# A change to a kernel

A Trainium2 kernel in raw Bass. Each change is traced through the code before it is run; then its result is given, and at the end why.

## The inputs

From the reference program:

~~~python
kernel_name = 'mk_conv_preact_d4_conv_nchw64_r2_196aa5'
~~~

The reference program's inputs, by name, type and shape:

~~~text
x: float32 [4, 32, 64, 64]
L0_conv_W: float32 [1, 1, 9216, 16]
L0_conv_pw: float32 [16, 32, 1, 1]
L0_conv_pb: float32 [16]
L0_conv_cw: float32 [16, 16, 3, 3]
L0_conv_cb: float32 [16]
L1_conv_weights: float32 [32, 32, 9]
L1_conv_tap_offsets: float32 [9, 2]
L2_conv_gk1: float32 [4, 16, 32, 4, 4]
L2_conv_gk2: float32 [4, 1, 16, 1, 1]
L2_conv_w1: float32 [4, 32, 32, 3, 3]
L2_conv_b1: float32 [4, 32]
L2_conv_gamma1: float32 [4, 32]
L2_conv_beta1: float32 [4, 32]
L2_conv_w2: float32 [4, 32, 32, 3, 3]
L2_conv_b2: float32 [4, 32]
L2_conv_gamma2: float32 [4, 32]
L2_conv_beta2: float32 [4, 32]
L3_conv_w1: float32 [10, 32, 32, 3, 3]
L3_conv_w2: float32 [10, 32, 32, 3, 3]
L3_conv_alpha: float32 [10]
L3_conv_bn1_gamma: float32 [32]
L3_conv_bn1_beta: float32 [32]
L3_conv_bn1_mean: float32 [32]
L3_conv_bn1_var: float32 [32]
L3_conv_bn2_gamma: float32 [32]
L3_conv_bn2_beta: float32 [32]
L3_conv_bn2_mean: float32 [32]
L3_conv_bn2_var: float32 [32]
~~~

## The kernel

This version passes the check below. Parts that the changes do not touch are left out, as marked.

~~~python
from contextlib import ExitStack
import concourse.bass as bass
from concourse import mybir
F32 = mybir.dt.float32
F32R = mybir.dt.float32r
I32 = mybir.dt.int32
ALU = mybir.AluOpType
ACT = mybir.ActivationFunctionType
AX = mybir.AxisListType
B, C, H, W = 4, 32, 64, 64
P = B * C
PIX = H * W
# ... lines 13 to 18 stand in the diff
CH = 512
NCH = PIX // CH
CR = CH // W
EPS = 1e-5
NT = H * PW // P
STRIP_T = 5
SL = STRIP_T * P
S0 = SL + 2 * PW
TIT = 2 * STRIP_T
STEPS = NT // TIT
REST = NT - STEPS * TIT
NDMA = 21
# ... lines 31 to 37 stand in the diff
FAR = H + 1
FROWS = 2 * FAR + H + 1
# ... lines 40 to 59 stand in the diff
        cursor = [nc.sbuf_base]
        def sb(name, shape, dt=F32, at=None):
            size = 4
            for n in shape[1:]:
                size *= n
            size = -(-size // 32) * 32
            if at is None:
                at = -(-cursor[0] // 32) * 32
                cursor[0] = at + size
            return nc.alloc_sbuf_tensor_at(name, shape, dt, offset=at), at, at + size
        def sem(name):
            return ctx.enter_context(nc.semaphore(name))
        X = sb("X", [P, PIX])[0]
        U, u_at, _ = sb("U", [P, PIX])
        IMG, img_at, _ = sb("IMG", [P, PH * PW])
        PAR = sb("PAR", [P, NPAR])[0]
        ST = sb("ST", [P, NCH, 6])[0]
        MV = sb("MV", [P, 2])[0]
# ... lines 78 to 84 stand in the diff
        CX = sb("CX", [P, TAPS])[0]
        XG = sb("XG", [P, 1])[0]
        CT = sb("CT", [P, TAPS])[0]
        OFF = sb("OFF", [P, 4, 2 * TAPS])[0]
        OFI = sb("OFI", [P, 2 * TAPS], I32)[0]
        FARN = sb("FARN", [P, 1], I32)[0]
# ... lines 91 to 101 stand in the diff
        HI = sb("HI", [P, PH * PW], F32R)[0]
        LO = sb("LO", [P, PH * PW], F32R)[0]
        P1 = sb("P1", [P, PH * PW])[0]
# ... lines 105 to 108 left out
        WB = sb("WB", [P, 3, CH], F32R)[0]
        WC = sb("WC", [96, CH], F32R)[0]
        PT, pt_at, _ = sb("PT", [P, 4 * CH + 64])
# ... lines 112 to 135 stand in the diff
        Q2 = sb("Q2", [P, 8, NE])[0]
        NA = sb("NA", [P, NE, 3])[0]
        AS = sb("AS", [P, 3])[0]
        OT = [sb(f"OT{i}", [P, CH])[0] for i in range(4)]
# ... lines 140 to 146 left out
        ps = [ctx.enter_context(nc.psum_tensor(f"ps{i}", [P, CH], F32)) for i in range(8)]
        x_in = [sem(f"x_in{i}") for i in range(4)]
        w_pw, w_cw, w_main, w_par, w_l1, w_l2, w_l3 = (sem(f"w_{n}") for n in ("pw", "cw", "main", "par", "l1", "l2", "l3"))
# ... lines 150 to 155 stand in the diff
        var_ready = sem("var_ready")
        rstd_ready = sem("rstd_ready")
        coef_ready = sem("coef_ready")
# ... lines 159 to 176 left out
        x1_done = sem("x1_done")
        image_by_vector = sem("image_by_vector")
        image_by_scalar = sem("image_by_scalar")
        stack_pads_zeroed = sem("stack_pads_zeroed")
        stack1_by_vector = sem("stack1_by_vector")
        stack1_by_scalar = sem("stack1_by_scalar")
        stack1_by_dma = [sem(f"stack1_by_dma{i}") for i in range(2)]
        conv1_done = sem("conv1_done")
        x2_done = sem("x2_done")
        norm2_done = sem("norm2_done")
        masked_conv1_done = sem("masked_conv1_done")
        bn1_ready = sem("bn1_ready")
        masked_conv2_done = sem("masked_conv2_done")
        bn_input_ready = sem("bn_input_ready")
# ... lines 191 to 208 stand in the diff
        z_sum_added = sem("z_sum_added")
        max_sum_done = sem("max_sum_done")
        minus_z_ready = sem("minus_z_ready")
        z_row6_done = sem("z_row6_done")
        conv4_done = sem("conv4_done")
        affine4_done = sem("affine4_done")
        out_rows_done = sem("out_rows_done")
        x3_shifted = sem("x3_shifted")
        out_written = [sem(f"out_written{i}") for i in range(4)]
        stats1_done = sem("stats1_done")
        averaged = sem("averaged")
        block0_in_sbuf = sem("block0_in_sbuf")
# ... lines 221 to 228 left out
        def rows(ap, r, n, c=1, w=W):
            return ap[:, r * PW:(r + n) * PW].rearrange("p (r c) -> p r c", c=PW)[:, :, c:c + w]
        def para_rows(q, h):
            return PARA[:, 16 * q * PW:16 * (q + 1) * PW].rearrange("p (r h c) -> p r h c", h=2, c=PW)[:, :, h, 0:W]
        def pw_bank(k):
# ... lines 234 to 244 stand in the diff
            for i in range(4):
                sp.dma_start(X[:, i * 1024:(i + 1) * 1024], x[:, i * 1024:(i + 1) * 1024]).then_inc(x_in[i], 16)
            sp.dma_start(PAR[:, :], par).then_inc(w_par, 16)
            sp.wait_ge(zeroed, Z_DIAG)
            for b in range(B):
                sp.dma_start(PWB[32 * b:32 * b + 32, :, b, :], pw).then_inc(w_pw, 16)
            for b in range(B):
                lo, up = slice(16 * b, 16 * b + 16), slice(64 + 16 * b, 80 + 16 * b)
                for p, slot, h, dy in ((lo, 0, 0, 0), (up, 0, 0, 1), (up, 0, 1, 0), (lo, 3, 0, 2), (lo, 3, 1, 1), (up, 3, 1, 2)):
                    sp.dma_start(CWB[p, slot:slot + 3, h, b, :], cw[:, dy, :, :]).then_inc(w_cw, 16)
# ... lines 255 to 274 left out
            def repeat_hi(half, n, count):
                m = n + 2 * PW
                sp.wait_ge(strip_hi[half], 16 * 12 * count)
                sp.dma_start(LS[half][0:96, :, 0:m].bitcast(F32), HS[half][0:96, :, 0:m].bitcast(F32)).then_inc(strip_ready[half], 16)
            for half in range(2):
                sp.wait_ge(hi_done, half + 2)
                stack_hi(half, half, SL)
                sp.wait_ge(lo_done, half + 2)
                stack_lo(half, half, SL)
                if half:
                    sp.wait_ge(lo_done, NCH)
# ... lines 286 to 296 stand in the diff
                for half in range(2):
                    s = 2 * it + half
                    sp.wait_ge(tile_done, (2 * it + half - 1) * B * STRIP_T)
# ... lines 300 to 303 left out
            sp.wait_ge(tile_done, (2 * STEPS - 1) * B * STRIP_T)
# ... lines 305 to 308 left out
            def copy_rows(img, groups, r0, r1, ready):
                n = (r1 - r0 - 1) * PW + W
                for b in range(B):
                    for g in range(groups):
                        a = r0 * PW
                        sp.dma_start(SK[32 * g:32 * g + 32, b, a:a + n], img[32 * b:32 * b + 32, a + g:a + g + n]).then_inc(ready, 16)
            sp.wait_ge(zeroed, Z_IMAGE)
            sp.wait_ge(image_by_vector, 2)
            sp.wait_ge(image_by_scalar, 2)
            copy_rows(IMG, 4, 19, 43, stack1_by_dma[0])
# ... lines 319 to 336 stand in the diff
        def _(gp):
            n = [0]
            def step(ins):
                n[0] += 1
                ins.then_inc(pool_step, 1)
                gp.wait_ge(pool_step, n[0])
            gp.memset(PWB[:, :, :, :], 0.0).then_inc(zeroed, 1)
            gp.memset(CWB[:, :, :, :], 0.0).then_inc(zeroed, 1)
            gp.memset(P1[:, :], 0.0).then_inc(zeroed, 1)
            gp.memset(PARA[:, :].rearrange("p (r c) -> p r c", c=PW)[:, :, W:PW], 0.0).then_inc(para_pads, 1)
            def clear_border(m):
                gp.memset(m[:, 0:PW + 1].bitcast(F32), 0.0).then_inc(zeroed, 1)
                gp.memset(m[:, PW + W + 1:(H + 1) * PW + W + 1].bitcast(F32).rearrange("p (r c) -> p r c", c=PW)[:, :, 0:PW - W], 0.0).then_inc(zeroed, 1)
                gp.memset(m[:, (H + 1) * PW + 1:PH * PW].bitcast(F32), 0.0).then_inc(zeroed, 1)
            clear_border(HI)
            clear_border(LO)
            gp.memset(MHALF[:, :], -0.5).then_inc(zeroed, 1)
# ... lines 354 to 361 stand in the diff
                gp.tensor_tensor(RS[:, :], VE[:, :], MHALF[:, 0:1], ALU.pow).then_inc(rstd_ready, 1)
                gp.wait_ge(rstd_ready, k)
            rstd(1)
            for k in range(NCH):
                gp.wait_ge(hi_done, k + 1)
                gp.tensor_tensor(rows(LO, 1 + k * CR, CR), U[:, k * CH:(k + 1) * CH].rearrange("p (r c) -> p r c", c=W),
                                 rows(HI, 1 + k * CR, CR).bitcast(F32), ALU.subtract).then_inc(lo_done, 1)
            step(gp.memset(AVG[:, :, :], 0.0))
            for b in range(B):
                step(gp.affine_select(out=AVG[:, :, :], in_=AVG[:, :, :], compare_op=ALU.not_equal, fill=1.0 / B,
                                      base=-32 * b, pattern=[[0, B], [-1, C]], channel_multiplier=1))
# ... lines 373 to 420 left out
            for y in range(4):
                step(gp.tensor_tensor(WT[:, :, :], W1R[:, :, :], CO[:, y:y + 1, :].broadcast_to([P, C, TAPS]), ALU.mult))
                for k in range(1, TAPS):
# ... lines 424 to 435 stand in the diff
                step(gp.tensor_tensor(sc, sc, MHALF[:, 0:1], ALU.pow))
                step(gp.tensor_tensor(sc, sc, PAR[:, g:g + 1], ALU.mult))
# ... lines 438 to 444 stand in the diff
                gp.memset(sk[:, :, :, 0:1], 0.0).then_inc(stack_pads_zeroed, 1)
                gp.memset(sk[:, :, :, W - last:W], 0.0).then_inc(stack_pads_zeroed, 1)
            gp.wait_ge(tile_done, 132)
            clear_pads(2)
            clear_border(IMG)
            gp.wait_ge(zeroed, Z_IMAGE)
            rstd(2)
            gp.wait_ge(far_known, 1)
# ... lines 453 to 479 stand in the diff
                gp.tensor_tensor(T2[e][:, 0:6 * W], U[:, 0:6 * W], Z[:, e, 0:6 * W], ALU.add)
                gp.tensor_tensor(T2[e][:, 6 * W:7 * W], U[:, (H - 1) * W:PIX], Z[:, e, 7 * W:8 * W], ALU.add).then_inc(first_rows_added, 1)
            xp = X[:, (H - 1 - PROWS) * W:(H - 1) * W].rearrange("p (r c) -> p r c", c=W)[:, :, 1:W - 1]
            for e in range(NE):
# ... lines 484 to 486 left out
                gp.tensor_tensor(xp, xp, RR[e % 2][:, :].rearrange("p (r c) -> p r c", c=W - 2), ALU.add).then_inc(pool_rows_added, 1)
            rstd(4)
        @block.scalar
        def _(act):
# ... lines 491 to 497 left out
            for k in range(NCH):
                act.wait_ge(pw_conv_done, k + 1)
                act.activation(rows(P1[0:64, :], 1 + k * CR, CR), pw_bank(k)[0:64, :].rearrange("p (r c) -> p r c", c=W), ACT.Relu,
                               bias=PAR[0:64, PB:PB + 1]).then_inc(p1_lower_done, 1)
                if k + 2 < NCH:
                    hi(k + 2)
            for q in range(4):
                act.wait_ge(para_conv_done, q + 1)
                act.activation(para_rows(q, 0), ps[4 + q % 2][0:64, :].rearrange("p (r c) -> p r c", c=W), ACT.Identity,
                               bias=PAR[0:64, CB:CB + 1]).then_inc(para_even_done, 1)
            with act.Fori(0, STEPS) as it:
                for pair in range(STRIP_T):
                    act.wait_ge(sums_transposed, it * TIT + 2 * pair + 2)
                    act.activation(P1[:, bass.ds(it * 2 * SL + pair * 2 * P, 2 * P)], pair_bank(pair), ACT.Copy).then_inc(block0_in_sbuf, 1)
            for pair in range(2):
                g = STEPS * TIT + 2 * pair
                n = min(2, NT - g)
                act.wait_ge(sums_transposed, g + n)
                act.activation(P1[:, g * P:(g + n) * P], pair_bank(pair)[:, 0:n * P], ACT.Copy).then_inc(block0_in_sbuf, 1)
# ... lines 517 to 527 stand in the diff
                        ins = norm(SK[32 * g:32 * g + 32, b, (1 + r0) * PW:(1 + r1) * PW].rearrange("p (r c) -> p r c", c=PW)[:, :, col0:col0 + width],
                                   r0, r1, slice(32 * b, 32 * b + 32), pixel0, pixel0 + width)
# ... lines 530 to 552 stand in the diff
                act.activation(Z[:, e, :], ps[e][:, :], ACT.Identity, bias=Q2[:, 6, e:e + 1], scale=Q2[:, 5, e:e + 1]).then_inc(z_done, 1)
            act.wait_ge(minus_z_ready, 1)
            up = U[:, (H - 1 - PROWS) * W:(H - 1) * W].rearrange("p (r c) -> p r c", c=W)[:, :, 1:W - 1]
            for e in range(NE):
                if e >= 2:
                    act.wait_ge(pool_rows_added, e - 1)
                act.activation(RR[e % 2][:, :].rearrange("p (r c) -> p r c", c=W - 2), up, ACT.Relu, bias=Z6[:, e, 1:2]).then_inc(pool_relu_done, 1)
            act.wait_ge(max_sum_done, 1)
            xe = X[:, 6 * W:(H - 1) * W].rearrange("p (r c) -> p r c", c=W)
            act.activation(xe[:, :, 0:1], xe[:, :, 0:1], ACT.Identity, bias=AS[:, 0:1]).then_inc(z_sum_added, 1)
            act.activation(xe[:, :, W - 1:W], xe[:, :, W - 1:W], ACT.Identity, bias=AS[:, 2:3]).then_inc(z_sum_added, 1)
            for i, (r0, r1) in enumerate(PARTS):
# ... lines 565 to 581 stand in the diff
            for k in range(NCH):
                pe.wait_ge(norm0_done, k + 1)
# ... lines 584 to 586 left out
                pe.matmul(pw_bank(k)[:, :], PWB[:, :, :, :], U[:, k * CH:(k + 1) * CH], start=True, stop=True).then_inc(pw_conv_done, 1)
            pe.wait_ge(w_cw, 16 * 6 * B)
            for q in range(4):
                pe.wait_ge(p1_lower_done, min(2 * q + 3, NCH))
# ... lines 591 to 610 left out
            def tile(half, t, b):
                px = lambda s, off, k=P: s[half][0:k, b, off + t * P:off + (t + 1) * P]
                for dy in range(3):
                    pe.matmul(ps[b][:, :], px(HS, dy * PW), WA[:, dy, :], start=(dy == 0), stop=False)
                    pe.matmul(ps[b][:, :], px(LS, dy * PW), WB[:, dy, :], start=False, stop=False)
                pe.matmul(ps[b][:, :], px(TS, 0, 96), WC[:, :], start=False, stop=True).then_inc(tile_done, 1)
# ... lines 617 to 646 left out
            def conv(k, wt, slots, done):
                for y in range(slots):
                    for b in range(B):
                        ins = pe.matmul(ps[k % 4][32 * b:32 * b + 32, :], wt(y), rows(SK[:, b, :], k * CR + y, CR, 0),
                                        start=(y == 0), stop=(y == slots - 1))
                ins.then_inc(done, 1)
            def engine_rows(k, ev, ea):
                if k < 2:
                    pe.wait_ge(ev, k + 1)
                    pe.wait_ge(ea, k + 1)
            pe.wait_ge(far_known, 1)
            far = pe.value_load(FARN[0:1, 0:1], min_val=0, max_val=1)
            with pe.If(far > 0):
                with pe.Fori(0, TAPS) as tap:
                    with pe.Fori(0, NCH) as k:
                        pe.wait_ge(far_window, tap * NCH + k + 1)
# ... lines 663 to 666 left out
            for k in range(NCH):
                engine_rows(k, stack1_by_vector, stack1_by_scalar)
                if k in (2, 5):
                    pe.wait_ge(stack1_by_dma[k // 5], 16 * 16)
# ... lines 671 to 709 stand in the diff
            def step(ins):
                n[0] += 1
                ins.then_inc(vector_step, 1)
                ve.wait_ge(vector_step, n[0])
            def coefs(k):
                step(ve.bn_aggr(MV[:, :], ST[:, :, :]))
                ve.tensor_scalar(VE[:, :], MV[:, 1:2], EPS, None, ALU.add).then_inc(var_ready, 1)
# ... lines 717 to 787 left out
            finish_chunk(NCH - 1)
            ve.wait_ge(stats1_done, NCH)
# ... lines 790 to 799 stand in the diff
                        ins = norm(SK[32 * g:32 * g + 32, b, (1 + r0) * PW:(1 + r1) * PW].rearrange("p (r c) -> p r c", c=PW)[:, :, col0:col0 + width],
                                   r0, r1, slice(32 * b, 32 * b + 32), pixel0, pixel0 + width)
# ... lines 802 to 811 stand in the diff
            ve.wait_ge(image_by_scalar, 3)
            ve.wait_ge(far_known, 1)
            far = ve.value_load(FARN[0:1, 0:1], min_val=0, max_val=1)
            with ve.If(far > 0):
                ve.memset(FE[:, :], 0.0).then_inc(far_image, 1)
                ve.memset(FS[:, :, :], 0.0).then_inc(far_image, 1)
                ve.memset(FB[:, :, :], 0.0).then_inc(far_image, 1)
                ve.wait_ge(far_image, 3)
                norm(rows(FE, FAR + 1, H), 0, H).then_inc(far_image, 1)
                ve.wait_ge(far_image, 4)
                with ve.Fori(0, TAPS) as tap:
                    row0 = ve.value_load(OFI[0:1, bass.ds(tap, 1)], min_val=0, max_val=2 * FAR)
                    col0 = ve.value_load(OFI[0:1, bass.ds(tap + TAPS, 1)], min_val=0, max_val=2 * FAR)
# ... lines 825 to 830 left out
                    with ve.Fori(0, NCH) as k:
# ... lines 832 to 838 left out
                        ve.tensor_tensor(xs, ps[7][:, :], xs, ALU.add).then_inc(far_added, 1)
                        ve.wait_ge(far_added, tap * NCH + k + 1)
                ve.memset(CX[:, :], 0.0).then_inc(far_over, 1)
            for k in range(NCH):
                ve.wait_ge(conv1_done, k + 1)
                xs = X[:, k * CH:(k + 1) * CH]
                ve.tensor_tensor(xs, ps[k % 4][:, :], xs, ALU.add).then_inc(x2_done, 1)
                ve.wait_ge(x2_done, k + 1)
                ins = ve.bn_stats(ST[:, k, :], xs)
# ... lines 848 to 862 stand in the diff
            ve.tensor_scalar(Q2[:, 7, 0:1], M2[:, 0, 1:2], EPS, None, ALU.add).then_inc(bn_input_ready, 1)
            step(ve.tensor_tensor(M2[:, 1, 0:1], M2[:, 0, 0:1], PAR[:, B1:B1 + 1], ALU.add))
            step(ve.tensor_tensor(M2[:, 1, 1:2], PAR[:, B1:B1 + 1], M2[:, 1, 0:1], ALU.subtract))
            ve.wait_ge(bn_power_done, 1)
            step(ve.tensor_tensor(Q2[:, 7, 2:3], Q2[:, 7, 1:2], PAR[:, G1:G1 + 1], ALU.mult))
# ... lines 868 to 884 stand in the diff
            step(ins)
            for i in (0, 2, 3, 5):
# ... lines 887 to 891 left out
            ve.tensor_copy(Q2[:, 0, :], M2[:, :, 0]).then_inc(bn_input_ready, 1)
# ... lines 893 to 941 left out
            ve.wait_ge(pool_rows_added, NE)
            for k in range(3, NCH):
# ... lines 944 to 962 stand in the diff
    from concourse.bass_utils import run_bass_kernel_spmd as run
    g = {k: np.asarray(v) for k, v in inputs.items()}
# ... lines 965 to 986 stand in the diff
    ins, args = {}, []
    for name, a in arrays.items():
# ... lines 989 to 994 left out
~~~

## The check

Each version is built for the chip and then run in the instruction-level simulator with its race detector on. The run must end, and the outputs must be finite and agree with the reference within bounds. A version can fail by a data race, a semaphore race, a deadlock, NaN or inf, wrong values, a read of memory that it has not written, or a refusal by the build. The simulator fills memory that was never written with NaN and refuses most reads of bytes that still belong to an earlier tile.

## Change 1, to the kernel above

~~~diff
--- before.py
+++ after.py
@@ -13,6 +13,7 @@
 E0 = 16
 NE = 4
 NM = 10
+MS = 3
 TAPS = 9
 PW = W + 2
 PH = 68
@@ -31,7 +32,10 @@
 CROWS = 8
 PROWS = 22
 REP = H - CROWS + 1
-QI = CROWS + 2
+HR = CROWS + 2
+CP_ROWS = 7
+QR = 16
+QROWS = QR + 2
 NIMG = PH * PW
 NPIX = B * PIX
 WIN = 3
@@ -40,20 +44,19 @@
 FCOLS = 2 * FAR + PW + 1
 Z_DIAG = 2
 Z_BORDER = Z_DIAG + 1 + 2 * 3 + 1
-Z_WEIGHT = Z_BORDER + 4
+Z_WEIGHT = Z_BORDER
 Z_IMAGE = Z_WEIGHT + 3
-Z_LATER = Z_IMAGE + 2
-Z_HIDDEN = Z_LATER + NE + 4
+Z_LATER = Z_IMAGE + 3
 SHARE4_V = [(b, g) for b in range(B) for g in range(4)][:10]
 SHARE4_A = [(b, g) for b in range(B) for g in range(4)][10:]
-SHARE3_V = [(b, g) for b in range(B) for g in range(3)][:8]
-SHARE3_A = [(b, g) for b in range(B) for g in range(3)][8:]
+IMG_V = 40
 PARTS = ((6, 24), (24, H - 1 - PROWS))
 def span(g):
     return max(g - 1, 0), max(1 - g, 0), W - abs(g - 1)
 PB, CB, B1, G1, BE1, B2, G2, BE2 = 0, 1, 2, 3, 4, 5, 9, 13
-N1G, N1B, N1M, N1V, N2G, N2B, N2M, N2V, AL, DY, DX = 17, 18, 19, 20, 21, 22, 23, 24, 25, 35, 44
-NPAR = 53
+N1G, N1B, N1M, N1V, N2G, N2B, N2M, N2V, AL, DY, DX = 17, 18, 19, 20, 21, 22, 23, 24, 25, 28, 37
+N1GR, N1VR = 46, 78
+NPAR = 110
 def build(nc, x, w0, pw, cw, w1, w2a, w2b, w3a, w3b, par, out):
     ctx = ExitStack()
     with ctx:
@@ -78,7 +81,7 @@
         VE = sb("VE", [P, 1])[0]
         RS = sb("RS", [P, 1])[0]
         NMR = sb("NMR", [P, 1])[0]
-        MHALF = sb("MHALF", [P, 4])[0]
+        MHALF = sb("MHALF", [P, C])[0]
         WE = sb("WE", [P, 4, C])[0]
         W1R = sb("W1R", [P, C, TAPS])[0]
         CO = sb("CO", [P, 4, TAPS])[0]
@@ -91,11 +94,9 @@
         FC = sb("FC", [P, 4, TAPS])[0]
         INS = sb("INS", [P, 2])[0]
         WT = sb("WT", [P, C, TAPS])[0]
-        W2A = sb("W2A", [P, 3, NE * C])[0]
-        W2B = sb("W2B", [P, NE, 3, C])[0]
-        W3A = sb("W3A", [P, 3 * C])[0]
-        W3B = sb("W3B", [P, 3 * C])[0]
+        SROW = sb("SROW", [P, C])[0]
         AVG = sb("AVG", [P, B, C])[0]
+        MIX = sb("MIX", [P, MS, B, C])[0]
         ID = sb("ID", [P, P])[0]
         S3 = sb("S3", [P, 8])[0]
         top = cursor[0]
@@ -112,24 +113,27 @@
         RA = sb("RA", [P, 3, CH], at=pt_at)[0]
         PWB = sb("PWB", [P, 2, B, E0])[0]
         CWB = sb("CWB", [P, 6, 2, B, E0])[0]
-        PARA, _, para_end = sb("PARA", [B * E0, H * PW])
+        PARA, para_at, _ = sb("PARA", [B * E0, H * PW])
+        WR3, _, wr3_end = sb("WR3", [P, MS, TAPS, C], at=para_at)
+        WR3B = sb("WR3B", [P, MS, TAPS, C], at=wr3_end)[0]
         PROD = [sb(f"PROD{i}", [P, CH])[0] for i in range(2)]
         RED = [sb(f"RED{i}", [P, P])[0] for i in range(2)]
-        WR3 = sb("WR3", [96, NM, 3 * C], at=para_end - NM * 3 * C * 4)[0]
-        WR3B = sb("WR3B", [96, NM, 3 * C], at=para_end - 2 * NM * 3 * C * 4)[0]
         assert cursor[0] <= nc.sbuf_usable_end, (cursor[0], nc.sbuf_usable_end)
         hi_end = cursor[0]
         cursor[0] = top
         SKF, _, skf_end = sb("SK", [P, B * NIMG])
         SK = SKF[:, :].rearrange("p (b n) -> p b n", b=B)
-        SH = SKF[:, 0:NE * B * QI * W].rearrange("p (e b n) -> p e b n", e=NE, b=B)
-        H1 = sb("H1", [P, B, CROWS * W])[0]
-        CS = sb("CS", [P, B, 7 * W])[0]
+        HP = sb("HP", [P, B, HR * PW])[0]
+        CP = sb("CP", [P, CP_ROWS * PW])[0]
+        HQ = sb("HQ", [P, B, QROWS * PW])[0]
         Z = sb("Z", [P, NE, CH])[0]
         Z6 = sb("Z6", [P, NE, W])[0]
         T2 = [sb(f"T2{i}", [P, CH])[0] for i in range(4)]
         RR = [sb(f"RR{i}", [P, PROWS * (W - 2)])[0] for i in range(2)]
-        IMG2 = sb("IMG2", [P, PH * PW])[0]
+        W2A = sb("W2A", [P, TAPS, NE * C])[0]
+        W2B = sb("W2B", [P, TAPS, C])[0]
+        W3A = sb("W3A", [P, TAPS, C])[0]
+        W3B = sb("W3B", [P, TAPS, C])[0]
         S1 = sb("S1", [P, 5, 6])[0]
         S2 = sb("S2", [P, NE, 3, 6])[0]
         M2 = sb("M2", [P, NE, 2])[0]
@@ -150,6 +154,9 @@
         zeroed = sem("zeroed")
         w0_split = sem("w0_split")
         w1_mixed = sem("w1_mixed")
+        mix_ready = sem("mix_ready")
+        w3_summed = sem("w3_summed")
+        w3_in_sbuf = sem("w3_in_sbuf")
         w3_mixed = sem("w3_mixed")
         pool_step = sem("pool_step")
         vector_step = sem("vector_step")
@@ -191,18 +198,14 @@
         bn_power_done = sem("bn_power_done")
         bn2_ready = sem("bn2_ready")
         z_done = sem("z_done")
-        stack3_by_vector = sem("stack3_by_vector")
-        stack3_by_scalar = sem("stack3_by_scalar")
-        stack3_by_dma = [sem(f"stack3_by_dma{i}") for i in range(2)]
         conv3_done = sem("conv3_done")
-        hidden3_done = sem("hidden3_done")
-        stack4_by_dma = [sem(f"stack4_by_dma{i}") for i in range(3)]
+        hidden3_by_vector = sem("hidden3_by_vector")
+        hidden3_by_scalar = sem("hidden3_by_scalar")
+        halo_by_vector = sem("halo_by_vector")
+        halo_by_scalar = sem("halo_by_scalar")
         compact_by_vector = sem("compact_by_vector")
-        compact_by_scalar = sem("compact_by_scalar")
         hidden_by_vector = sem("hidden_by_vector")
         hidden_by_scalar = sem("hidden_by_scalar")
-        hidden_stack_by_vector = sem("hidden_stack_by_vector")
-        hidden_stack_by_scalar = sem("hidden_stack_by_scalar")
         first_rows_added = sem("first_rows_added")
         pool_relu_done = sem("pool_relu_done")
         pool_rows_added = sem("pool_rows_added")
@@ -234,11 +237,12 @@
             return ps[(6, 7, 0, 1)[k % 4]]
         def pair_bank(pair):
             return ps[4 + pair % 4][:, 0:2 * P]
-        def hidden_copy(e, g):
-            pixel0, col0, width = span(g)
-            src = H1[32 * e:32 * e + 32, :, :].rearrange("p b (r c) -> p b r c", c=W)[:, :, :, pixel0:pixel0 + width]
-            dst = SH[32 * g:32 * g + 32, e, :, W:(1 + CROWS) * W].rearrange("p b (r c) -> p b r c", c=W)[:, :, :, col0:col0 + width]
-            return dst, src
+        def hidden_rows(b, r, n):
+            return HP[:, b, r * PW:(r + n) * PW].rearrange("p (r c) -> p r c", c=PW)[:, :, 1:1 + W]
+        def quarter_rows(q, b0, b1, r, n):
+            return HQ[32 * q:32 * q + 32, b0:b1, r * PW:(r + n) * PW].rearrange("p b (r c) -> p b r c", c=PW)[:, :, :, 1:1 + W]
+        def half_rows(b, h):
+            return HQ[:, b, (1 + h * CR) * PW:(1 + (h + 1) * CR) * PW].rearrange("p (r c) -> p r c", c=PW)[:, :, 1:1 + W]
         block = ctx.enter_context(nc.Block())
         @block.sync
         def _(sp):
@@ -286,11 +290,9 @@
                     sp.wait_ge(pw_conv_done, NCH)
                 stack_third(half, half, SL)
                 repeat_hi(half, SL, 1)
-            sp.dma_start(W2A[0:96, :, :], w2a).then_inc(w_l2, 16)
-            sp.dma_start(W2B[0:96, :, :, :], w2b).then_inc(w_l2, 16)
             sp.wait_ge(pt_done, 5)
-            sp.dma_start(WR3[:, :, :], w3a).then_inc(w_l3, 16)
-            sp.dma_start(WR3B[:, :, :], w3b).then_inc(w_l3, 16)
+            sp.dma_start(WR3[:, :, :, :], w3a).then_inc(w_l3, 16)
+            sp.dma_start(WR3B[:, :, :, :], w3b).then_inc(w_l3, 16)
             for g in range(4):
                 sp.dma_start(W1R[32 * g:32 * g + 32, :, :], w1).then_inc(w_l1, 16)
             with sp.Fori(1, STEPS) as it:
@@ -319,18 +321,12 @@
             sp.wait_ge(image_by_vector, 3)
             sp.wait_ge(image_by_scalar, 3)
             copy_rows(IMG, 4, 43, 67, stack1_by_dma[1])
-            sp.wait_ge(image_by_vector, 5)
-            sp.wait_ge(image_by_scalar, 5)
-            copy_rows(IMG, 3, 18, 42, stack3_by_dma[0])
-            sp.wait_ge(image_by_vector, 6)
-            sp.wait_ge(image_by_scalar, 6)
-            copy_rows(IMG, 3, 42, 66, stack3_by_dma[1])
-            for i, (r0, r1, k) in enumerate(((0, 18, 3), (18, 42, 6), (42, 66, 8))):
-                sp.wait_ge(hidden3_done, k)
-                copy_rows(IMG2, 3, r0, r1, stack4_by_dma[i])
-            for k in range(NCH):
-                sp.wait_ge(out_rows_done, k + 1)
-                sp.dma_start(out[:, k * CH:(k + 1) * CH], OT[k % 4][:, :]).then_inc(out_written[k % 4], 16)
+            sp.dma_start(W2A[:, :, :], w2a).then_inc(w_l2, 16)
+            sp.dma_start(W2B[:, :, :], w2b).then_inc(w_l2, 16)
+            for n in range(NCH):
+                k = 2 * (n % 4) + 1 - n // 4
+                sp.wait_ge(out_rows_done, n + 1)
+                sp.dma_start(out[:, k * CH:(k + 1) * CH], OT[n % 4][:, :]).then_inc(out_written[n % 4], 16)
             for i in range(4):
                 sp.wait_ge(out_written[i], 16 * NCH // 4)
         @block.gpsimd
@@ -354,8 +350,6 @@
             step(gp.memset(ID[:, :], 0.0))
             step(gp.affine_select(out=ID[:, :], in_=ID[:, :], compare_op=ALU.not_equal, fill=1.0, base=0,
                                   pattern=[[-1, P]], channel_multiplier=1))
-            for w in (W2A[96:128, :, :], W2B[96:128, :, :, :], W3A[96:128, :], W3B[96:128, :]):
-                gp.memset(w, 0.0).then_inc(zeroed, 1)
             gp.wait_ge(zeroed, Z_WEIGHT)
             def rstd(k):
                 gp.wait_ge(var_ready, k)
@@ -424,12 +418,11 @@
                     ins = gp.tensor_tensor(WT[:, :, 0] if k < TAPS - 1 else WE[:, y, :], WT[:, :, 0], WT[:, :, k], ALU.add)
                     step(ins)
             gp.memset(CT[:, :], 0.0).then_inc(w1_mixed, 1)
-            gp.wait_ge(w_l3, 32)
-            for raw, eff in ((WR3, W3A[0:96, :]), (WR3B, W3B[0:96, :])):
-                step(gp.tensor_scalar(eff, raw[:, 0, :], PAR[0:96, AL:AL + 1], None, ALU.mult))
-                for e in range(1, NM):
-                    step(gp.tensor_scalar(raw[:, e, :], raw[:, e, :], PAR[0:96, AL + e:AL + e + 1], None, ALU.mult))
-                    step(gp.tensor_tensor(eff, eff, raw[:, e, :], ALU.add))
+            for m in range(MS):
+                step(gp.tensor_scalar(MIX[:, m, :, :], AVG[:, :, :], PAR[:, AL + m:AL + m + 1], float(B), ALU.mult, ALU.mult))
+            step(gp.tensor_scalar(SROW[:, :], PAR[:, N1VR:N1VR + C], 1.0, EPS, ALU.mult, ALU.add))
+            step(gp.tensor_tensor(SROW[:, :], SROW[:, :], MHALF[:, :], ALU.pow))
+            step(gp.tensor_tensor(SROW[:, :], SROW[:, :], PAR[:, N1GR:N1GR + C], ALU.mult))
             for i, (g, be, m, v) in enumerate(((N1G, N1B, N1M, N1V), (N2G, N2B, N2M, N2V))):
                 sc, sh = S3[:, 2 * i:2 * i + 1], S3[:, 2 * i + 1:2 * i + 2]
                 step(gp.tensor_scalar(sc, PAR[:, v:v + 1], 1.0, EPS, ALU.mult, ALU.add))
@@ -438,7 +431,7 @@
                 step(gp.tensor_tensor(sh, PAR[:, m:m + 1], sc, ALU.mult))
                 step(gp.tensor_tensor(sh, PAR[:, be:be + 1], sh, ALU.subtract))
             step(gp.tensor_scalar(S3[:, 4:5], S3[:, 3:4], -1.0, None, ALU.mult))
-            gp.memset(CT[:, :], 0.0).then_inc(w3_mixed, 1)
+            gp.memset(CT[:, :], 0.0).then_inc(mix_ready, 1)
             def clear_pads(last):
                 gp.memset(SK[:, :, 0:PW], 0.0).then_inc(stack_pads_zeroed, 1)
                 sk = SK[:, :, PW:19 * PW].rearrange("p b (r c) -> p b r c", c=PW)
@@ -453,27 +446,16 @@
             far = gp.value_load(FARN[0:1, 0:1], min_val=0, max_val=1)
             with gp.If(far > 0):
                 gp.wait_ge(far_over, 1)
-            for m in (CS[:, :, :], IMG2[:, :]):
+            for m in (CP[:, :], HP[:, :, :], HQ[:, :, :]):
                 gp.memset(m, 0.0).then_inc(zeroed, 1)
-            gp.wait_ge(conv1_done, NCH)
-            for e in range(NE):
-                gp.memset(SH[:, e, :, 0:W], 0.0).then_inc(zeroed, 1)
             rstd(3)
-            sh = SH[:, :, :, :].rearrange("p e b (r c) -> p (e b) r c", c=W)
-            gp.memset(SH[96:128, :, :, :], 0.0).then_inc(zeroed, 1)
-            gp.wait_ge(zeroed, Z_HIDDEN - 3)
-            gp.memset(sh[0:96, :, QI - 1, :], 0.0).then_inc(zeroed, 1)
-            gp.wait_ge(zeroed, Z_HIDDEN - 2)
-            gp.memset(sh[0:96, :, :, 0], 0.0).then_inc(zeroed, 1)
-            gp.wait_ge(zeroed, Z_HIDDEN - 1)
-            gp.memset(sh[0:96, :, :, W - 1], 0.0).then_inc(zeroed, 1)
-            gp.wait_ge(zeroed, Z_HIDDEN)
             gp.wait_ge(bn_input_ready, 1)
             gp.tensor_tensor(Q2[:, 7, 1:2], Q2[:, 7, 0:1], MHALF[:, 0:1], ALU.pow).then_inc(bn_power_done, 1)
             gp.wait_ge(bn_input_ready, 4)
-            gp.tensor_tensor(Q2[:, 4, :], Q2[:, 3, :], MHALF[:, :], ALU.pow).then_inc(bn_power_done, 1)
-            gp.wait_ge(masked_conv2_done, NE)
-            clear_pads(1)
+            gp.tensor_tensor(Q2[:, 4, :], Q2[:, 3, :], MHALF[:, 0:NE], ALU.pow).then_inc(bn_power_done, 1)
+            gp.wait_ge(w3_in_sbuf, 2)
+            gp.tensor_tensor(W3A[:, :, :], W3A[:, :, :], SROW[:, :].rearrange("p (a o) -> p a o", a=1).broadcast_to([P, TAPS, C]),
+                             ALU.mult).then_inc(w3_mixed, 1)
             gp.wait_ge(norm2_done, 1)
             for e in range(NE):
                 gp.wait_ge(z_done, e + 1)
@@ -517,11 +499,11 @@
             def norm(out_ap, k0, k1, p=slice(0, P), c0=0, c1=W):
                 return act.activation(out_ap, X[p, k0 * W:k1 * W].rearrange("p (r c) -> p r c", c=W)[:, :, c0:c1], ACT.Identity,
                                       bias=NMR[p, 0:1], scale=RS[p, 0:1])
-            def image_and_stack(base, groups, first_rows, share, own):
+            def image_and_stack(base, first_rows, share, own):
                 act.wait_ge(coef_ready, base)
                 for k in (3, 5):
                     norm(rows(IMG, 1 + k * CR, CR), k * CR, (k + 1) * CR).then_inc(image_by_scalar, 1)
-                act.wait_ge(stack_pads_zeroed, 3 if groups == 4 else 6)
+                act.wait_ge(stack_pads_zeroed, 3)
                 for n, (r0, r1) in enumerate(((0, first_rows), (first_rows, first_rows + CR))):
                     for b, g in share:
                         pixel0, col0, width = span(g)
@@ -530,23 +512,17 @@
                     ins.then_inc(own, 1)
                     if n == 0:
                         norm(rows(IMG, 1 + 7 * CR, CR), 7 * CR, 8 * CR).then_inc(image_by_scalar, 1)
-            image_and_stack(1, 4, CR + 2, SHARE4_A, stack1_by_scalar)
+            image_and_stack(1, CR + 2, SHARE4_A, stack1_by_scalar)
             act.wait_ge(coef_ready, 2)
             act.wait_ge(zeroed, Z_LATER)
-            for b, g in SHARE3_A:
-                pixel0, col0, width = span(g)
-                ins = norm(CS[32 * g:32 * g + 32, b, W:5 * W].rearrange("p (r c) -> p r c", c=W)[:, :, col0:col0 + width],
-                           0, 4, slice(32 * b, 32 * b + 32), pixel0, pixel0 + width)
-            ins.then_inc(compact_by_scalar, 1)
             act.activation(U[:, :], X[:, :], ACT.Identity, bias=NMR[:, 0:1], scale=RS[:, 0:1]).then_inc(norm2_done, 1)
+            act.wait_ge(w3_summed, 1)
+            for i, w in enumerate((W3A, W3B)):
+                act.activation(w[:, :, :], ps[5 + i][:, 0:TAPS * C].rearrange("p (t o) -> p t o", o=C), ACT.Copy).then_inc(w3_in_sbuf, 1)
             act.wait_ge(bn1_ready, 1)
             for b in (1, 3):
-                act.activation(H1[:, b, 0:5 * W], ps[b][:, 0:5 * W], ACT.Relu, bias=Q2[:, 7, 3:4], scale=Q2[:, 7, 2:3]).then_inc(hidden_by_scalar, 1)
-            act.wait_ge(hidden_by_vector, 3)
-            act.wait_ge(hidden_by_scalar, 2)
-            act.wait_ge(zeroed, Z_HIDDEN)
-            for e in range(NE):
-                act.activation(*hidden_copy(e, 0), ACT.Copy).then_inc(hidden_stack_by_scalar, 1)
+                act.activation(hidden_rows(b, 1, 5), ps[b][:, 0:5 * W].rearrange("p (r c) -> p r c", c=W), ACT.Relu, bias=Q2[:, 7, 3:4],
+                               scale=Q2[:, 7, 2:3]).then_inc(hidden_by_scalar, 1)
             act.wait_ge(bn2_ready, 1)
             for e in range(NE):
                 act.wait_ge(z_row6_done, e + 1)
@@ -565,17 +541,23 @@
                 act.wait_ge(max_sum_done, i + 1)
                 xh = X[:, r0 * W:r1 * W].rearrange("p (r c) -> p r c", c=W)[:, :, 1:W - 1]
                 act.activation(xh, xh, ACT.Identity, bias=AS[:, 1:2]).then_inc(z_sum_added, 1)
-            image_and_stack(3, 3, CR + 1, SHARE3_A, stack3_by_scalar)
+            act.wait_ge(coef_ready, 3)
+            norm(rows(IMG, 1 + IMG_V, H - IMG_V), IMG_V, H).then_inc(image_by_scalar, 1)
             act.wait_ge(w3_mixed, 1)
-            act.wait_ge(zeroed, Z_LATER)
-            for k in range(NCH):
-                act.wait_ge(conv3_done, k + 1)
-                act.activation(rows(IMG2, 1 + k * CR, CR), ps[k % 4][:, :].rearrange("p (r c) -> p r c", c=W), ACT.Relu,
-                               bias=S3[:, 1:2], scale=S3[:, 0:1]).then_inc(hidden3_done, 1)
-            act.wait_ge(image_by_vector, 7)
-            act.wait_ge(stack3_by_vector, 2)
-            act.wait_ge(stack3_by_scalar, 2)
+            act.wait_ge(image_by_vector, 4)
+            act.wait_ge(image_by_scalar, 4)
             act.activation(X[:, :], X[:, :], ACT.Identity, bias=S3[:, 3:4]).then_inc(x3_shifted, 1)
+            for h in range(2):
+                act.wait_ge(conv3_done, h + 1)
+                for b in range(2):
+                    act.activation(half_rows(b, h), ps[4 * h + b][:, :].rearrange("p (r c) -> p r c", c=W), ACT.Relu,
+                                   bias=S3[:, 1:2]).then_inc(hidden3_by_scalar, 1)
+                act.wait_ge(hidden3_by_scalar, 2 * h + 2)
+                for q in range(3):
+                    if h == 0:
+                        act.activation(quarter_rows(q, 0, 2, QR + 1, 1), quarter_rows(q + 1, 0, 2, 1, 1), ACT.Copy).then_inc(halo_by_scalar, 1)
+                    else:
+                        act.activation(quarter_rows(q + 1, 0, 2, 0, 1), quarter_rows(q, 0, 2, QR, 1), ACT.Copy).then_inc(halo_by_scalar, 1)
         @block.tensor
         def _(pe):
             pe.wait_ge(w_pw, 64)
@@ -671,39 +653,55 @@
                 if k >= 4:
                     pe.wait_ge(x2_done, k - 3)
                 conv(k, lambda y: WE[:, y, :], 4, conv1_done)
+            pe.wait_ge(mix_ready, 1)
+            pe.wait_ge(w_l3, 32)
+            for i, w in enumerate((WR3, WR3B)):
+                for m in range(MS):
+                    ins = pe.matmul(ps[5 + i][:, 0:TAPS * C], MIX[:, m, :, :], w[:, m, :, :], start=(m == 0), stop=(m == MS - 1))
+            ins.then_inc(w3_summed, 1)
             pe.wait_ge(w_l2, 32)
             pe.wait_ge(compact_by_vector, 1)
-            pe.wait_ge(compact_by_scalar, 1)
-            for b in range(B):
-                for dy in range(3):
-                    ins = pe.matmul(ps[b][:, 0:5 * W], W2A[:, dy, :], CS[:, b, dy * W:(dy + 5) * W], start=(dy == 0), stop=(dy == 2))
-                ins.then_inc(masked_conv1_done, 1)
-            for e in range(NE):
-                pe.wait_ge(hidden_stack_by_vector, 2 * e + 2)
-                pe.wait_ge(hidden_stack_by_scalar, e + 1)
-                for dy in range(3):
+            for t in range(TAPS):
+                for b in range(B):
+                    p = slice(32 * b, 32 * b + 32)
+                    ins = pe.matmul(ps[b][:, 0:5 * W], W2A[p, t, :], rows(CP[p, :], t // 3, 5, t % 3), start=(t == 0), stop=(t == TAPS - 1))
+            ins.then_inc(masked_conv1_done, 1)
+            pe.wait_ge(hidden_by_vector, 3)
+            pe.wait_ge(hidden_by_scalar, 2)
+            for t in range(TAPS):
+                for e in range(NE):
+                    p = slice(32 * e, 32 * e + 32)
                     for b in range(B):
-                        ins = pe.matmul(ps[e][32 * b:32 * b + 32, :], W2B[:, e, dy, :], SH[:, e, b, dy * W:(dy + CROWS) * W],
-                                        start=(dy == 0), stop=(dy == 2))
-                ins.then_inc(masked_conv2_done, 1)
+                        ins = pe.matmul(ps[e][32 * b:32 * b + 32, :], W2B[p, t, :], rows(HP[p, b, :], t // 3, CROWS, t % 3),
+                                        start=(t == 0), stop=(t == TAPS - 1))
+            ins.then_inc(masked_conv2_done, 1)
             for i, q in ((0, 0), (1, 2)):
                 pe.wait_ge(bn_input_ready, 2 + i)
                 pe.matmul(ps[4][:, 8 * i:8 * i + NE], AVG[:, :, :], Q2[:, q, :], start=True, stop=True).then_inc(averaged, 1)
             pe.wait_ge(w3_mixed, 1)
-            for k in range(NCH):
-                engine_rows(k, stack3_by_vector, stack3_by_scalar)
-                if k in (2, 5):
-                    pe.wait_ge(stack3_by_dma[k // 5], 16 * 12)
-                if k >= 4:
-                    pe.wait_ge(hidden3_done, k - 3)
-                conv(k, lambda y: W3A[:, 32 * y:32 * y + 32], 3, conv3_done)
-            for k in range(NCH):
-                if k in (0, 2, 5):
-                    pe.wait_ge(stack4_by_dma[(k + 1) // 3], 16 * 12)
-                pe.wait_ge(hidden3_done, min(5 + k, NCH))
-                if k >= 4:
-                    pe.wait_ge(affine4_done, k - 3)
-                conv(k, lambda y: W3B[:, 32 * y:32 * y + 32], 3, conv4_done)
+            pe.wait_ge(image_by_vector, 4)
+            pe.wait_ge(image_by_scalar, 4)
+            for h in range(2):
+                for t in range(TAPS):
+                    for b in range(B):
+                        p = slice(32 * b, 32 * b + 32)
+                        for q in range(4):
+                            ins = pe.matmul(ps[4 * h + b][32 * q:32 * q + 32, :], W3A[p, t, :], rows(IMG[p, :], QR * q + CR * h + t // 3, CR, t % 3),
+                                            start=(t == 0), stop=(t == TAPS - 1))
+                ins.then_inc(conv3_done, 1)
+            pe.wait_ge(hidden3_by_vector, 4)
+            pe.wait_ge(hidden3_by_scalar, 4)
+            for n in range(2):
+                h = 1 - n
+                pe.wait_ge(halo_by_vector, 3 * n + 3)
+                pe.wait_ge(halo_by_scalar, 3 * n + 3)
+                for t in range(TAPS):
+                    for q in range(4):
+                        p = slice(32 * q, 32 * q + 32)
+                        for b in range(B):
+                            ins = pe.matmul(ps[4 * n + q][32 * b:32 * b + 32, :], W3B[p, t, :], rows(HQ[p, b, :], CR * h + t // 3, CR, t % 3),
+                                            start=(t == 0), stop=(t == TAPS - 1))
+                ins.then_inc(conv4_done, 1)
         @block.vector
         def _(ve):
             n = [0]
@@ -790,10 +788,10 @@
             def norm(out_ap, k0, k1, p=slice(0, P), c0=0, c1=W):
                 return ve.tensor_scalar(out_ap, X[p, k0 * W:k1 * W].rearrange("p (r c) -> p r c", c=W)[:, :, c0:c1],
                                         MV[p, 0:1], RS[p, 0:1], ALU.subtract, ALU.mult)
-            def image_and_stack(groups, first_rows, share, own, whole):
+            def image_and_stack(first_rows, share, own):
                 for k in (2, 4):
                     norm(rows(IMG, 1 + k * CR, CR), k * CR, (k + 1) * CR).then_inc(image_by_vector, 1)
-                ve.wait_ge(stack_pads_zeroed, 3 if groups == 4 else 6)
+                ve.wait_ge(stack_pads_zeroed, 3)
                 for n, (r0, r1) in enumerate(((0, first_rows), (first_rows, first_rows + CR))):
                     for b, g in share:
                         pixel0, col0, width = span(g)
@@ -802,10 +800,8 @@
                     ins.then_inc(own, 1)
                     if n == 0:
                         norm(rows(IMG, 1 + 6 * CR, CR), 6 * CR, 7 * CR).then_inc(image_by_vector, 1)
-                if whole:
-                    norm(rows(IMG, 1, 2 * CR), 0, 2 * CR).then_inc(image_by_vector, 1)
             coefs(2)
-            image_and_stack(4, CR + 2, SHARE4_V, stack1_by_vector, False)
+            image_and_stack(CR + 2, SHARE4_V, stack1_by_vector)
             ve.wait_ge(stack1_by_vector, 2)
             ve.wait_ge(stack1_by_scalar, 2)
             ve.wait_ge(image_by_vector, 3)
@@ -848,15 +844,11 @@
             step(ins)
             coefs(3)
             ve.wait_ge(zeroed, Z_LATER)
-            for b, g in SHARE3_V:
-                pixel0, col0, width = span(g)
-                ins = norm(CS[32 * g:32 * g + 32, b, W:5 * W].rearrange("p (r c) -> p r c", c=W)[:, :, col0:col0 + width],
-                           0, 4, slice(32 * b, 32 * b + 32), pixel0, pixel0 + width)
-            ins.then_inc(compact_by_vector, 1)
+            norm(rows(CP, 1, 4), 0, 4).then_inc(compact_by_vector, 1)
             step(ve.memset(S1[:, 4, :], 0.0))
             step(ve.memset(S1[:, 4, 0:6:3], (NPIX - B * 5 * W) / 2.0))
+            ve.wait_ge(masked_conv1_done, 1)
             for b in range(B):
-                ve.wait_ge(masked_conv1_done, b + 1)
                 ins = ve.bn_stats(S1[:, b, :], ps[b][:, 0:5 * W])
             step(ins)
             step(ve.bn_aggr(M2[:, 0, :], S1[:, :, :]))
@@ -868,17 +860,13 @@
             ve.scalar_tensor_tensor(Q2[:, 7, 3:4], M2[:, 1, 1:2], Q2[:, 7, 2:3], PAR[:, BE1:BE1 + 1], ALU.mult, ALU.add).then_inc(bn1_ready, 1)
             ve.wait_ge(bn1_ready, 1)
             for b in (0, 2):
-                step(ve.tensor_scalar(H1[:, b, 0:5 * W], ps[b][:, 0:5 * W], Q2[:, 7, 2:3], Q2[:, 7, 3:4], ALU.mult, ALU.add))
-                ve.tensor_scalar(H1[:, b, 0:5 * W], H1[:, b, 0:5 * W], 0.0, None, ALU.max).then_inc(hidden_by_vector, 1)
-            ve.tensor_scalar(H1[:, :, 5 * W:CROWS * W], Q2[:, 7, 3:4].rearrange("p (a c) -> p a c", a=1).broadcast_to([P, B, 3 * W]), 0.0, None, ALU.max).then_inc(hidden_by_vector, 1)
-            ve.wait_ge(hidden_by_vector, 3)
-            ve.wait_ge(hidden_by_scalar, 2)
-            ve.wait_ge(zeroed, Z_HIDDEN)
+                step(ve.tensor_scalar(hidden_rows(b, 1, 5), ps[b][:, 0:5 * W].rearrange("p (r c) -> p r c", c=W), Q2[:, 7, 2:3], Q2[:, 7, 3:4],
+                                      ALU.mult, ALU.add))
+                ve.tensor_scalar(hidden_rows(b, 1, 5), hidden_rows(b, 1, 5), 0.0, None, ALU.max).then_inc(hidden_by_vector, 1)
+            ve.tensor_scalar(HP[:, :, 6 * PW:9 * PW].rearrange("p b (r c) -> p b r c", c=PW)[:, :, :, 1:1 + W],
+                             Q2[:, 7, 3:4].rearrange("p (a b c) -> p a b c", a=1, b=1).broadcast_to([P, B, 3, W]), 0.0, None, ALU.max).then_inc(hidden_by_vector, 1)
+            ve.wait_ge(masked_conv2_done, 1)
             for e in range(NE):
-                for g in (1, 2):
-                    ve.tensor_copy(*hidden_copy(e, g)).then_inc(hidden_stack_by_vector, 1)
-            for e in range(NE):
-                ve.wait_ge(masked_conv2_done, e + 1)
                 ve.bn_stats(S2[:, e, 0, :], ps[e][:, 0:6 * W])
                 ve.bn_stats(S2[:, e, 1, :], ps[e][:, 6 * W:7 * W])
                 ins = ve.bn_stats(S2[:, e, 2, :], ps[e][:, 7 * W:8 * W])
@@ -944,19 +932,31 @@
                 ins = ve.bn_stats(ST[:, k, :], X[:, k * CH:(k + 1) * CH])
             step(ins)
             coefs(4)
-            image_and_stack(3, CR + 1, SHARE3_V, stack3_by_vector, True)
-            ve.wait_ge(image_by_vector, 7)
-            ve.wait_ge(image_by_scalar, 6)
-            for k in range(NCH):
-                ve.wait_ge(conv4_done, k + 1)
-                ve.scalar_tensor_tensor(T2[k % 4][:, :].rearrange("p (r c) -> p r c", c=W), ps[k % 4][:, :].rearrange("p (r c) -> p r c", c=W),
+            norm(rows(IMG, 1, IMG_V), 0, IMG_V).then_inc(image_by_vector, 1)
+            ve.wait_ge(w3_mixed, 1)
+            for h in range(2):
+                ve.wait_ge(conv3_done, h + 1)
+                for b in range(2, 4):
+                    ve.tensor_scalar(half_rows(b, h), ps[4 * h + b][:, :].rearrange("p (r c) -> p r c", c=W), S3[:, 1:2], 0.0,
+                                     ALU.add, ALU.max).then_inc(hidden3_by_vector, 1)
+                ve.wait_ge(hidden3_by_vector, 2 * h + 2)
+                for q in range(3):
+                    if h == 0:
+                        ve.tensor_copy(quarter_rows(q, 2, 4, QR + 1, 1), quarter_rows(q + 1, 2, 4, 1, 1)).then_inc(halo_by_vector, 1)
+                    else:
+                        ve.tensor_copy(quarter_rows(q + 1, 2, 4, 0, 1), quarter_rows(q, 2, 4, QR, 1)).then_inc(halo_by_vector, 1)
+            ve.wait_ge(image_by_vector, 4)
+            ve.wait_ge(image_by_scalar, 4)
+            ve.wait_ge(x3_shifted, 1)
+            for n in range(NCH):
+                k = 2 * (n % 4) + 1 - n // 4
+                ve.wait_ge(conv4_done, n // 4 + 1)
+                ve.scalar_tensor_tensor(T2[n % 4][:, :].rearrange("p (r c) -> p r c", c=W), ps[n][:, :].rearrange("p (r c) -> p r c", c=W),
                                         S3[:, 2:3], rows(IMG, 1 + k * CR, CR), ALU.mult, ALU.add).then_inc(affine4_done, 1)
-                ve.wait_ge(affine4_done, k + 1)
-                if k == 0:
-                    ve.wait_ge(x3_shifted, 1)
-                if k >= 4:
-                    ve.wait_ge(out_written[k % 4], 16 * (k // 4))
-                ve.scalar_tensor_tensor(OT[k % 4][:, :], T2[k % 4][:, :], S3[:, 4:5], X[:, k * CH:(k + 1) * CH], ALU.max, ALU.add).then_inc(out_rows_done, 1)
+                ve.wait_ge(affine4_done, n + 1)
+                if n >= 4:
+                    ve.wait_ge(out_written[n % 4], 16 * (n // 4))
+                ve.scalar_tensor_tensor(OT[n % 4][:, :], T2[n % 4][:, :], S3[:, 4:5], X[:, k * CH:(k + 1) * CH], ALU.max, ALU.add).then_inc(out_rows_done, 1)
 def kernel(**inputs):
     import numpy as np
     import concourse.bacc as bacc
@@ -965,22 +965,25 @@
     col = lambda a: np.tile(a, P // a.size).reshape(P, 1)
     row = lambda a: np.broadcast_to(a.reshape(1, -1), (P, a.size))
     eo = lambda a: np.tile(a.T, (B, 1))
+    slots = lambda a: np.concatenate([a, np.zeros((4 * MS - NM,) + a.shape[1:], a.dtype)]).reshape((MS, 4) + a.shape[1:])
     par = np.concatenate(
         [col(g['L0_conv_pb']), col(g['L0_conv_cb'])]
         + [g['L2_conv_' + n].reshape(P, 1) for n in ('b1', 'gamma1', 'beta1')]
         + [eo(g['L2_conv_' + n]) for n in ('b2', 'gamma2', 'beta2')]
         + [col(g['L3_conv_bn%d_%s' % (i, n)]) for i in (1, 2) for n in ('gamma', 'beta', 'mean', 'var')]
-        + [row(g['L3_conv_alpha']), row(g['L1_conv_tap_offsets'][:, 0]), row(g['L1_conv_tap_offsets'][:, 1])], axis=1)
+        + [np.repeat(slots(g['L3_conv_alpha']).T, C, axis=0), row(g['L1_conv_tap_offsets'][:, 0]), row(g['L1_conv_tap_offsets'][:, 1])]
+        + [row(g['L3_conv_bn1_' + n]) for n in ('gamma', 'var')], axis=1)
+    four = lambda a: np.tile(a, (B,) + (1,) * (a.ndim - 1))
     arrays = {
         'x': g['x'].reshape(P, PIX),
         'w0': g['L0_conv_W'].reshape(C, C, TAPS, E0).transpose(2, 1, 0, 3).reshape(TAPS, C, C * E0),
         'pw': np.broadcast_to(g['L0_conv_pw'].reshape(E0, C).T[:, None, :], (C, 2, E0)),
         'cw': g['L0_conv_cw'].transpose(1, 2, 3, 0),
         'w1': g['L1_conv_weights'].transpose(1, 0, 2),
-        'w2a': g['L2_conv_w1'].transpose(4, 2, 3, 0, 1).reshape(96, 3, NE * C),
-        'w2b': g['L2_conv_w2'].transpose(4, 2, 0, 3, 1).reshape(96, NE, 3, C),
-        'w3a': g['L3_conv_w1'].transpose(4, 2, 0, 3, 1).reshape(96, NM, 3 * C),
-        'w3b': g['L3_conv_w2'].transpose(4, 2, 0, 3, 1).reshape(96, NM, 3 * C),
+        'w2a': four(g['L2_conv_w1'].transpose(2, 3, 4, 0, 1).reshape(C, TAPS, NE * C)),
+        'w2b': g['L2_conv_w2'].transpose(0, 2, 3, 4, 1).reshape(P, TAPS, C),
+        'w3a': slots(g['L3_conv_w1']).transpose(1, 3, 0, 4, 5, 2).reshape(P, MS, TAPS, C),
+        'w3b': slots(g['L3_conv_w2']).transpose(1, 3, 0, 4, 5, 2).reshape(P, MS, TAPS, C),
         'par': par,
     }
     nc = bacc.Bacc("TRN2", target_bir_lowering=False, num_devices=1)
~~~

### Trace

1. Hunks in order.
 - Constants: `MS`, `HR`, `CP_ROWS`, `QR`, `QROWS`, new zeroed thresholds, `IMG_V`, `NPAR` 53 to 110.
 - SBUF: `MHALF` widened; `SROW` and `MIX` new below `top`. `W2A/W2B/W3A/W3B` move above `top`. `WR3` is at `para_at`, `WR3B` at `wr3_end`. `HP`, `CP`, `HQ` replace `SH`, `H1`, `CS`, `IMG2`.
 - Semaphores: `mix_ready`, `w3_summed`, `w3_in_sbuf`, the hidden3 and halo pairs; stack3 and stack4 removed.
 - Sync: `W2A/W2B` loads move after the stack-1 copies; output order permuted.
 - GpSimd: `MIX`, `SROW`, three memsets, scaling of `W3A`.
 - Scalar: weight copies from banks 5 and 6, `HP` rows, half of `HQ`.
 - Tensor: weight sums, tap-wise convolutions.
 - Vector: `CP`, `HP`, the other half of `HQ`, final loop.
 - Host: packed weights and parameters.

2. Do the zeroed counts agree? `PWB`, `CWB` give 2, `P1` 3, two borders 9, `MHALF` 10 = `Z_WEIGHT`. IMG's border gives 13 = `Z_IMAGE`; CP, HP, HQ give 16 = `Z_LATER`. They agree.

3. Are parameters and weights laid out alike? AL 25..27, DY 28..36, DX 37..45, N1GR 46..77, N1VR 78..109: 110 columns. Partition 32s+cin, slot m holds expert 4m+s in both `slots(...).transpose(1, 3, 0, 4, 5, 2)` and the repeated alpha. `MIX` is AVG (1/4) times alpha times 4, so the matmul sums over s and cin to the mixed kernel in every 32-partition group. The last two slots are zeros. N = 288 fp32 fits one bank. Values are right.

4. Masked convolutions. CP has image rows 0..3 at rows 1..4; five outputs need rows 0..6, which are its seven rows. HP needs rows 0..9: 1..5 computed, 6..8 constant, 0 and 9 zero. Row tile b writes only bank b in the first, and row tile e only bank e in the second, so no two row tiles share a bank. Bank quadrants each start at t = 0; the Trainium skill's PSUM page gives `has_written` per bank and quadrant, so these starts do not disturb each other. The PE waits `hidden_by_vector` 3 and `hidden_by_scalar` 2 before overwriting the banks.

5. Third layer. IMG counts: 2, 3, then 4 on each engine; the waits ask for 4. conv3 h=0 fills banks 0..3, h=1 banks 4..7. Bank 4's averaged columns and banks 5, 6 were consumed before `w3_mixed` and the last image norm. Row tile b stays in bank 4h+b. HQ: h=0 writes rows 1..8, h=1 rows 9..16. With h=0, three bottom halos (row 17 from row 1 of q+1) make 3; with h=1 three top halos make 6. conv4 n=0 is h=1, reading rows 8..17 after 3; n=1 reads rows 0..9 after 6. Both wait hidden counts 4. Closed.

6. Output order: n = 0 gives k=1, n=3 gives 7, n=4 gives 0, n=7 gives 6. Bank n holds q = n%4, h = 1 for n<4, so k = 2q+1, then 2q. `out_written[n % 4]` asks 16 for n=4..7. Right.

7. Deadlock? The PE after conv1 needs `mix_ready` (GpSimd before `rstd(2)`) and `w_l3` 32; scalar then copies and raises `w3_in_sbuf` 2; GpSimd reaches that wait after bn_input_ready 4, which needs `averaged`, issued before the PE's `w3_mixed` wait. No cycle.

8. Who owns the bytes under `W2A`? Offsets from `top`: SK 71808, HP +10560 = 82368, CP +1856 = 84224, HQ +19008 = 103232, Z 111424, Z6 112448, T2 120640, RR (2 x 5472) 131584. W2A is 131584..136192, W2B ..137344, W3A ..138496, W3B ..139648.

9. Where is `WR3`? In the other layout: HI, LO, P1 = 53856. Lines 105 to 108 are left out; they must supply HS, LS, TS, WA. HS and LS with pitch S0 = 772 take 12352 each, 49408 for four. WA, used like WB, takes 6144. The wait on `pw_conv_done` just before `stack_third(1, ...)` fits TS1 lying over U. Then WB and WC add 8192, PT 8448, PWB 512, CWB 3072. With TS over U and IMG, `para_at` = 129632, WR3 = 129632..133088, WR3B = 133088..136544.

10. Space under that reading: `top` adds up to 58080, so 58080 + 129632 + 16896 + 5120 = 209728, below about 212,800 if the base is 0. The old layout gives 211584. Putting a TS strip of 10240 inside would exceed the limit, which supports the reading. Only a WA placed elsewhere would put WR3 at 123488..130400, wholly inside RR. The unseen lines do not settle this.

11. Does anything order the two uses? The new load `sp.dma_start(W2A[:, :, :], w2a)` comes after `copy_rows(... stack1_by_dma[1])`, behind `image_by_vector` 3 and `image_by_scalar` 3. The reader of WR3 and WR3B is the PE after conv1, signalled by `w3_summed`, for which sync never waits. The PE waits `w_l2` 32 only after those matmuls. So the W2A write and the WR3 read are unordered. The sync program also never waits `w_l3` before it issues the second load; the Trainium skill's DMA page says that two DMAs through the same engine are not ordered. Under step 9's addresses that is a race on bytes 131584..136192. It would also leave wrong weights.

12. Other aliases of WR3: HP, CP and HQ end at 103232, before it. S1 starts at 139648, beyond it. RR is written by scalar only after its wait on `w3_summed`. FE, FS and FB are at unseen places and matter only when `far > 0`. SK ends at 71808. The old design mixed WR3 on GpSimd before `rstd(2)`, which ordered every later writer; the new one keeps WR3 alive until after conv1, and that protection is gone.

13. Weighing: arithmetic, counts, banks and halos close. The one fault met is the unordered W2A load over raw weights still to be read. It depends on addresses from left-out lines, but the space sum makes the overlapping placement the likelier one. The forecast is a data race between the W2A DMA and the PE's reads of WR3 and WR3B; if WA lies elsewhere, the version should pass.

Verdict before the run: it fails with a data race (chance of passing: 42 in 100).

### Result

The version failed with a data race.

~~~text
RaceCondition: Single-core race (core 0)
READ(WR3_93) without proper synchronization with prior op WRITE(W2A_111) that updates w_l2 to 16, but this READ only waited on w_l2 >= 0. The prior op is SDMA packets on HWDGE queue of SP (qSPDynamicHW) engines 0,1,2,3,4,5,6,7,8,9,10,11,12,13,14,15 (#306 on engine 0).
Prior Instruction I-706 :  SP DMACopy out=[dt.float32@W2A_111_set:[[1152, 128], [1, 1152]]] in=[dt.float32@in_w2a_set:[[1152, 128], [1, 1152]]] queue=qSPDynamicHW mode=Copy oob_is_err=True cce_op=AluOpType.bypass single_packet=False ant_dge_precooked=True  update:S[w_l2]+=16
Current Instruction I-2518 :  PE Matmult out=[dt.float32@ps5_set:[[512, 128], [1, 288]]] in=[dt.float32@WR3_93_set+288:[[864, 128], [1, 288]], dt.float32@MIX_73_set+128:[[384, 128], [1, 128]]] start_tensor_calc=False stop_tensor_calc=False tile_size=(128, 128) tile_position=(0, 0) 
~~~

## Trying a fix

Step 11 found this. `W2A_111` is the load, `WR3_93_set+288` is slot m=1; by steps 8 and 9 slot 0 ends at 130784, below 131584, so slot 1 is hit first. A repair needs sync to wait for `w3_summed` before the `W2A` and `W2B` loads.

~~~diff
--- before.py
+++ after.py
@@ -322,4 +322,5 @@
             sp.wait_ge(image_by_scalar, 3)
             copy_rows(IMG, 4, 43, 67, stack1_by_dma[1])
+            sp.wait_ge(w3_summed, 1)
             sp.dma_start(W2A[:, :, :], w2a).then_inc(w_l2, 16)
             sp.dma_start(W2B[:, :, :], w2b).then_inc(w_l2, 16)
~~~

The last weight-sum matmul raises `w3_summed`, so both loads start after every read of `WR3` and `WR3B`. No cycle appears: the stack-1 copies that `conv1` needs are issued before the new wait, and the PE asks for `w_l2` only after the sums. No memory is added. The remaining risk is a later fault that the early stop hid; counts, banks and halos close on paper. Chance of passing: 82 in 100.

The patched version passed the check.

The pass confirms that one wait on `w3_summed` closes the pair and that no deadlock or later fault follows under the drawn inputs; the patched version was not run on a chip. It cures the fault: each `WR3` load is ordered too, through `w_l3`. The addresses rest on step 9's left-out lines. The second-layer loads are now issued only after `conv1` and the weight sums. Placing the weight tiles clear of `WR3` would be another mend.

## Why change 1 failed

The rule, from the code and the message, is that a DMA into shared bytes must be ordered after the last use of the old contents, here by a wait or by a chain of waits. Before the change, `W2A` lay below `top`, clear of `WR3`, and GpSimd finished mixing before `rstd(2)`. The fault is real on a chip: the load can land before `conv1` ends and corrupt the raw weights (not run).

The trace in hindsight. Steps 8, 9 and 11 decided it. The recounts hold: `top` 58080, `para_at` 129632, total 209728, `RR` 5472 each. Step 9 inferred left-out tiles; the message settles its doubt, since under the alternative 123488..130400 `WR3` would not touch `W2A`. Step 11's range omits `W2B` at 136192..137344, which covers the last 352 bytes of `WR3B`; the patched version's wait stands before that load as well. Step 11's pair of loads was not reported. Step 3 is wrong that the weight matmul sums over cin: `MIX` is non-zero only where the input channel matches, so the sum runs over the experts alone and each input channel keeps its own output partition. Step 12 left `FE`, `FS` and `FB` open. Their places are not printed, and the pass does not show whether the path with `far > 0` was taken.

To carry over. When a change makes an aliased buffer live longer or moves a load target into the later layout, add up both layouts in bytes. Then check that each write into shared bytes, by a DMA or by an engine, is ordered after the old tile's last use.
